# Reworked opening of the two-lane (lower and upper row halves) TensorE schedule: order of the first second-layer and evidence products, their semaphores, and the interleave of the two streams

A Trainium2 kernel in raw Bass, reviewed for correctness before it was run.

## The reference

~~~python
import numpy as np
import jax
import jax.numpy as jnp
def _softmax(x, axis=-1):
    return jax.nn.softmax(x, axis=axis)
def _gelu(x):
    return jax.nn.gelu(x, approximate=True)
def _silu(x):
    return jax.nn.silu(x)
def _sigmoid(x):
    return jax.nn.sigmoid(x)
def _layernorm(x, axis=-1, eps=1e-05):
    m = jnp.mean(x, axis=axis, keepdims=True)
    v = jnp.var(x, axis=axis, keepdims=True)
    return (x - m) / jnp.sqrt(v + eps)
def _scatter_add(tgt, idx, src, axis=0):
    return tgt.at[idx].add(src)
def _segment_sum(src, seg, n):
    return jax.ops.segment_sum(src, seg, n)
kernel_name = 'mk_pixart_seq_d1_seqx_r4_8f379d'
def setup_inputs(seed: int=0):
    np.random.seed(seed)
    _w = jnp.asarray
    def _rec_inputs():
        import jax
        import jax.numpy as jnp
        _rk = jax.random.key(seed)
        x = -0.0003929 + 0.9999 * jax.random.normal(jax.random.fold_in(_rk, 1), (8, 512, 256), jnp.float32)
        _lenS = 512 - jax.random.randint(jax.random.fold_in(_rk, 7), (8,), 0, max(1, 512 // 4) + 1, jnp.int32)
        _lenS2 = 64 - jax.random.randint(jax.random.fold_in(_rk, 8), (8,), 0, max(1, 64 // 4) + 1, jnp.int32)
        cond_1024 = 0.00782532 + 1.00527 * jax.random.normal(jax.random.fold_in(_rk, 11), (8, 256), jnp.float32)
        _ctx_1024P = jax.random.normal(jax.random.fold_in(_rk, 12), (8, 16, 256), jnp.float32)
        _ctx_1024c = jax.random.dirichlet(jax.random.fold_in(_rk, 512), 0.3 * jnp.ones((16,), jnp.float32), (8, 64))
        _ctx_1024t = jnp.einsum('bsk,bkd->bsd', _ctx_1024c, _ctx_1024P)
        _ctx_1024t = _ctx_1024t * jax.lax.rsqrt(jnp.mean(jnp.square(_ctx_1024t)) + 1e-12) * 0.953939
        ctx_1024 = -0.000761806 + 0.999296 * (_ctx_1024t + 0.3 * jax.random.normal(jax.random.fold_in(_rk, 612), (8, 64, 256), jnp.float32))
        return (x, cond_1024, ctx_1024)
    x, cond_1024, ctx_1024 = _rec_inputs()
    def _L0_xcond_setup():
        import jax, jax.numpy as jnp
        import numpy as np
        H = 256
        RH = 2 * H
        E = 3
        B, T, P = (8, 512, 64)
        LN_EPS = 1e-05
        def _layer_norm(x, gamma, beta):
            mu = jnp.mean(x, axis=-1, keepdims=True)
            var = jnp.mean(jnp.square(x - mu), axis=-1, keepdims=True)
            return (x - mu) * jax.lax.rsqrt(var + LN_EPS) * gamma + beta
        key = jax.random.key(seed)
        ks = jax.random.split(key, 24)
        s = lambda fan_in: 1.0 / np.sqrt(fan_in)
        inp = {'mix_hidden_states': jax.random.normal(ks[0], (B, T, H), jnp.float32), 'global_anchor': jax.random.normal(ks[1], (B, H), jnp.float32), 'prototype_bank': jax.random.normal(ks[2], (B, P, H), jnp.float32), 'ln_gamma': jnp.ones((H,), jnp.float32), 'ln_beta': jnp.zeros((H,), jnp.float32), 'Wq': jax.random.normal(ks[3], (H, H), jnp.float32) * s(H), 'Wk': jax.random.normal(ks[4], (H, H), jnp.float32) * s(H), 'Wv': jax.random.normal(ks[5], (H, H), jnp.float32) * s(H), 'router_W': jax.random.normal(ks[6], (3 * H, E), jnp.float32) * s(3 * H), 'router_b': jnp.zeros((E,), jnp.float32), 'e_w1': jax.random.normal(ks[7], (E, 3 * H, RH), jnp.float32) * s(3 * H), 'e_b1': jnp.zeros((E, RH), jnp.float32), 'e_w2': jax.random.normal(ks[8], (E, RH, H), jnp.float32) * s(RH), 'e_b2': jnp.zeros((E, H), jnp.float32), 'gate_w1': jax.random.normal(ks[9], (3 * H, H), jnp.float32) * s(3 * H), 'gate_b1': jnp.zeros((H,), jnp.float32), 'gate_w2': jax.random.normal(ks[10], (H, H), jnp.float32) * s(H), 'gate_b2': jnp.zeros((H,), jnp.float32), 'out_w': jax.random.normal(ks[11], (H, H), jnp.float32) * s(H), 'out_b': jnp.zeros((H,), jnp.float32)}
        return inp
    _L0_xcond_all = _L0_xcond_setup()
    _L0_xcond_in = {k: v for k, v in _L0_xcond_all.items() if k in ('ln_gamma', 'ln_beta', 'Wq', 'Wk', 'Wv', 'router_W', 'router_b', 'e_w1', 'e_b1', 'e_w2', 'e_b2', 'gate_w1', 'gate_b1', 'gate_w2', 'gate_b2', 'out_w', 'out_b')}
    del _L0_xcond_all
    return {'x': x, 'cond_1024': cond_1024, 'ctx_1024': ctx_1024, 'L0_xcond_ln_gamma': _L0_xcond_in['ln_gamma'], 'L0_xcond_ln_beta': _L0_xcond_in['ln_beta'], 'L0_xcond_Wq': _L0_xcond_in['Wq'], 'L0_xcond_Wk': _L0_xcond_in['Wk'], 'L0_xcond_Wv': _L0_xcond_in['Wv'], 'L0_xcond_router_W': _L0_xcond_in['router_W'], 'L0_xcond_router_b': _L0_xcond_in['router_b'], 'L0_xcond_e_w1': _L0_xcond_in['e_w1'], 'L0_xcond_e_b1': _L0_xcond_in['e_b1'], 'L0_xcond_e_w2': _L0_xcond_in['e_w2'], 'L0_xcond_e_b2': _L0_xcond_in['e_b2'], 'L0_xcond_gate_w1': _L0_xcond_in['gate_w1'], 'L0_xcond_gate_b1': _L0_xcond_in['gate_b1'], 'L0_xcond_gate_w2': _L0_xcond_in['gate_w2'], 'L0_xcond_gate_b2': _L0_xcond_in['gate_b2'], 'L0_xcond_out_w': _L0_xcond_in['out_w'], 'L0_xcond_out_b': _L0_xcond_in['out_b']}
def reference(x, cond_1024, ctx_1024, L0_xcond_ln_gamma, L0_xcond_ln_beta, L0_xcond_Wq, L0_xcond_Wk, L0_xcond_Wv, L0_xcond_router_W, L0_xcond_router_b, L0_xcond_e_w1, L0_xcond_e_b1, L0_xcond_e_w2, L0_xcond_e_b2, L0_xcond_gate_w1, L0_xcond_gate_b1, L0_xcond_gate_w2, L0_xcond_gate_b2, L0_xcond_out_w, L0_xcond_out_b):
    import jax
    import jax.numpy as jnp
    def _L0_xcond_ref(mix_hidden_states, global_anchor, prototype_bank, ln_gamma, ln_beta, Wq, Wk, Wv, router_W, router_b, e_w1, e_b1, e_w2, e_b2, gate_w1, gate_b1, gate_w2, gate_b2, out_w, out_b):
        import jax, jax.numpy as jnp
        import numpy as np
        H = 256
        RH = 2 * H
        E = 3
        B, T, P = (8, 512, 64)
        LN_EPS = 1e-05
        def _layer_norm(x, gamma, beta):
            mu = jnp.mean(x, axis=-1, keepdims=True)
            var = jnp.mean(jnp.square(x - mu), axis=-1, keepdims=True)
            return (x - mu) * jax.lax.rsqrt(var + LN_EPS) * gamma + beta
        x = mix_hidden_states
        nx = _layer_norm(x, ln_gamma, ln_beta)
        q = nx @ Wq
        k = prototype_bank @ Wk
        v = prototype_bank @ Wv
        scores = jnp.einsum('bth,bph->btp', q, k) * H ** (-0.5)
        weights = jax.nn.softmax(scores, axis=-1)
        evidence = jnp.einsum('btp,bph->bth', weights, v)
        anchor = jnp.broadcast_to(global_anchor[:, None, :], nx.shape)
        combined = jnp.concatenate([nx, evidence, anchor], axis=-1)
        router_logits = combined @ router_W + router_b
        router_probs = jax.nn.softmax(router_logits, axis=-1)
        h = jax.nn.silu(jnp.einsum('btc,ecr->bter', combined, e_w1) + e_b1)
        expert_out = jnp.einsum('bter,erh->bteh', h, e_w2) + e_b2
        routed = jnp.sum(expert_out * router_probs[..., None], axis=-2)
        g = jax.nn.sigmoid(jax.nn.silu(combined @ gate_w1 + gate_b1) @ gate_w2 + gate_b2)
        refined_delta = g * (routed @ out_w + out_b)
        return x + refined_delta
    x = _L0_xcond_ref(x, cond_1024, ctx_1024, L0_xcond_ln_gamma, L0_xcond_ln_beta, L0_xcond_Wq, L0_xcond_Wk, L0_xcond_Wv, L0_xcond_router_W, L0_xcond_router_b, L0_xcond_e_w1, L0_xcond_e_b1, L0_xcond_e_w2, L0_xcond_e_b2, L0_xcond_gate_w1, L0_xcond_gate_b1, L0_xcond_gate_w2, L0_xcond_gate_b2, L0_xcond_out_w, L0_xcond_out_b)
    return x
_drawn_inputs = setup_inputs
def setup_inputs(seed=0):
    import zlib
    import numpy as np
    out = dict(_drawn_inputs(seed))
    spreads = {'L0_xcond_ln_gamma': (1.0, 0.2),
     'L0_xcond_ln_beta': (0.0, 0.622),
     'L0_xcond_router_b': (0.0, 0.8),
     'L0_xcond_e_b1': (0.0, 0.41),
     'L0_xcond_e_b2': (0.0, 0.1),
     'L0_xcond_gate_b1': (0.0, 0.8),
     'L0_xcond_gate_b2': (0.0, 0.8),
     'L0_xcond_out_b': (0.0, 0.1)}
    factors = {}
    for name, (base, spread) in spreads.items():
        noise = np.random.default_rng([zlib.crc32(name.encode()), seed]).standard_normal(out[name].shape)
        drawn = base * np.exp(spread * noise) if base else spread * noise
        out[name] = jnp.asarray(drawn.astype(out[name].dtype))
    for name, factor in factors.items():
        out[name] = (out[name] * factor).astype(out[name].dtype)
    return out
~~~

## The kernel before

This version passed the check below.

Parts that the change does not touch are left out, as marked.

~~~python
from contextlib import ExitStack
import concourse.bass as bass
from concourse import mybir
F32 = mybir.dt.float32
F32R = mybir.dt.float32r
ALU = mybir.AluOpType
ACT = mybir.ActivationFunctionType
AX_X = mybir.AxisListType.X
PART = 128
LN_EPS = 1e-05
SPLIT_PASSES = ((0, 0), (0, 1), (1, 0))
HI, LO = 0, 1
def build(nc, x, cond, ctx, ln_gamma, ln_beta, Wq, Wk, Wv, router_W, router_b,
          e_w1, e_b1, e_w2, e_b2, gate_w1, gate_b1, gate_w2, gate_b2, out_w, out_b, out):
    B, T, H = x.shape
    NP = ctx.shape[1]
    E, _, R = e_w1.shape
    KC = H // PART
    NT = T // PART
    GB = H // PART
    EB = R // PART
    NB = GB + E * EB
    NCOL = NB * PART
    RP = 4
    TURN0 = 1
    NPAIR = B // 2
    STACK0 = 3
    assert 2 * NP == PART and B * NP == 512 and T == 512 and KC == 2
    FIRST = [0] + [GB + EB * e for e in range(E)]
    COUNT = [GB] + [EB] * E
    COLS = [slice(f * PART, (f + n) * PART) for f, n in zip(FIRST, COUNT)]
    NG = 1 + E
    GROUP_OF = [g for g in range(NG) for _ in range(COUNT[g])]
    FIRST_NORM = (2, 3)
    NORM_SLOTS = ((8, 13), (7, 9)) + (B - 2) * ((4, 8),)
    SUM_SLOTS = ((), (10, 12)) + (B - 2) * ((9, 10),)
    QUADS = 4
    QROWS = PART // QUADS
    assert QUADS * KC * QROWS == H
    LAG = 2
    SLOTS = B * NB
    EARLY = 2
    LANES0 = 2 * NB
    LANE_LAG = LAG + 1
    BEHIND = 11
    HALF = PART // 2
    es = ExitStack()
    with es:
        def sb(name, shape, dt=F32):
            return es.enter_context(nc.sbuf_tensor(name, shape, dt))
        def sem(name):
            return es.enter_context(nc.semaphore(name))
        NJ = T // QROWS
        HRING = 3
        SC = NP + 2 * RP
        VGAP = 16
        VCOL = VGAP + NCOL
        ROUTER = slice(GB * PART, GB * PART + RP)
        VCOLS = [slice(0, ROUTER.stop)] + [slice(VGAP + c.start, VGAP + c.stop) for c in COLS[1:]]
        VDST = [COLS[0]] + VCOLS[1:]
        NROWS = NB + 4 * KC + E * KC + B * KC
        ident = sb("ident", [PART, PART])
        ones8 = sb("ones8", [8, PART])
        zb = sb("zb", [PART, NB, B])
        cols = sb("cols", [PART, NROWS])
        part_red = sb("part_red", [NP, 2, NJ])
        whole_red = sb("whole_red", [NP, 2, NJ])
        w1n = sb("w1n", [PART, 2, KC, NCOL], F32R)
        w2 = sb("w2", [PART, 2, E * EB, H], F32R)
        gw2 = sb("gw2", [PART, 2, GB, H], F32R)
        vw = sb("vw", [PART, 2, NCOL], F32R)
        nx = sb("nx", [PART, 2, 2, KC, T], F32R)
        h = sb("h", [PART, HRING, 2, T], F32R)
        wT = sb("wT", [PART, 2, T], F32R)
        hf = sb("hf", [PART, 2, T])
        nxf = sb("nxf", [PART, KC, T])
# ... lines 77 to 88 left out
        CT = 32
        first_use = ExitStack()
        qkr = first_use.enter_context(nc.sbuf_tensor("qkr", [PART, 2, KC, STACK0, SC], F32R))
        z_rows = first_use.enter_context(nc.sbuf_tensor("z_rows", [PART, PART], F32))
        cond_cols = first_use.enter_context(nc.sbuf_tensor("cond_cols", [PART, KC, CT], F32))
        first_use.close()
        wTx = sb("wTx", [PART, 2, T], F32R)
        fill = sb("fill", [PART, 32])
        ve = sb("ve", [PART, NT])
# ... lines 98 to 100 left out
        xq_blocks = xq[:, :, :].rearrange("p j (k a) -> p k j a", k=KC)
        warm = h[:, HRING - 1, LO, 0:2 * PART]
        nxf_blocks = nxf[:, :, :].rearrange("p k (j b) -> p k j b", b=QROWS)
        soft_blocks = soft[:, :].rearrange("p (j a) -> p j a", a=QROWS)
# ... lines 105 to 109 left out
        RK = 3 * KC
# ... lines 111 to 114 left out
        C_COND = C_B2 + E * KC
        C_GB2 = C_COND + B * KC
        C_OUTB = C_GB2 + KC
# ... lines 118 to 135 left out
        rdiff_dram = nc.dram_tensor("rdiff_dram", [E - 1, H], F32, kind="Internal").ap()
        xhat_dram = nc.dram_tensor("xhat_dram", [T, H], F32, kind="Internal").ap()
        prob_dram = nc.dram_tensor("prob_dram", [RP, T], F32, kind="Internal").ap()
        WORK = 5120 + 8
        gap = sb("gap", [PART, 8])
        raw = ExitStack()
        w1v = raw.enter_context(nc.sbuf_tensor("w1v", [PART, KC, VCOL], F32))
        vT = raw.enter_context(nc.sbuf_tensor("vT", [PART, KC, B * NP], F32))
        STAGES = 3
        stage = raw.enter_context(nc.sbuf_tensor("stage", [PART, STAGES, KC, 512], F32))
        work = raw.enter_context(nc.sbuf_tensor("work", [PART, WORK], F32))
# ... lines 147 to 167 left out
        HI_STAGE = (None, 2, 0, 1)
        stage_hi = sb("stage_hi", [PART, STAGES, KC, 512], F32R)
        kept = sb("kept", [PART, 3584])
        VGATE = VCOLS[0].stop
        HIGHS = KC * VGATE + KC * (B * NP - PART)
# ... lines 173 to 176 left out
        VREST = KC * (B * NP - PART)
# ... lines 178 to 180 left out
        VSPLITS = ("w1v1", "w1v3", "w1v2", "w1v0", "vT")
        VSPLIT = {n: i + 1 for i, n in enumerate(VSPLITS)}
        bank = [es.enter_context(nc.psum_tensor(f"bank{i}", [PART, 512], F32)) for i in range(8)]
        GT_BANK = (4, 6)
        PAIR_BANK = (7, 7, 7, 7)
        LANE_PAIR_BANK = 6
        FIRST_PAIR_BANK = (4, 3, 7, 7)
        B2_BANK = 6
        ZBIAS_BANK = (2, 5, 7, 7)
        def pair_bank(pair, g):
            return FIRST_PAIR_BANK[g] if pair == 0 else PAIR_BANK[g] if pair == 1 else LANE_PAIR_BANK
        ZB, AB, MB = (0, 1, 2), (3, 4, 5), (6, 7)
        SUMS = (AB[1], MB[1], AB[0], AB[2])
        LAST_BANKS = (AB[0], AB[2], AB[1], MB[1])
        def sum_bank(u):
            return SUMS[u % 4] if u >= 2 * NG * (LANES0 // NB) else AB[u % 3]
        assert (2 * (NG * B - 1)) % 4 == 2
        s_x = sem("s_x")
# ... lines 199 to 201 left out
        s_rows, s_eb2, s_wk, s_wq, s_wv = (sem(n) for n in ("s_rows", "s_eb2", "s_wk", "s_wq", "s_wv"))
        s_ctx = [sem(f"s_ctx{n}") for n in range(2)]
        s_wr, s_ow, s_owq, s_gw2 = (sem(n) for n in ("s_wr", "s_ow", "s_owq", "s_gw2"))
        s_w1v = [sem(f"s_w1v{c}") for c in range(NG)]
        s_stage = [sem(f"s_stage{i}") for i in range(STAGES)]
        s_dup = [sem(f"s_dup{c}") for c in range(NG)]
        s_out = sem("s_out")
        s_pool0 = sem("s_pool0")
        s_prep = sem("s_prep")
        s_warm = sem("s_warm")
        s_pv = sem("s_pv")
        s_pa = sem("s_pa")
        s_w1hi, s_w1lo = sem("s_w1hi"), sem("s_w1lo")
        s_gwhi, s_gwlo = sem("s_gwhi"), sem("s_gwlo")
        s_zbc, s_zcp, s_zbt = sem("s_zbc"), sem("s_zcp"), sem("s_zbt")
        s_zb = sem("s_zb")
        s_b2p, s_b2o = sem("s_b2p"), sem("s_b2o")
        s_vwp, s_phi, s_plo = sem("s_vwp"), sem("s_phi"), sem("s_plo")
        s_vhi, s_vlo = sem("s_vhi"), sem("s_vlo")
        s_ewT, s_ehi, s_elo = sem("s_ewT"), sem("s_ehi"), sem("s_elo")
        s_owhi, s_owlo = sem("s_owhi"), sem("s_owlo")
        s_fold, s_fhi, s_flo = sem("s_fold"), sem("s_fhi"), sem("s_flo")
        s_ve, s_rstd, s_xhat = sem("s_ve"), sem("s_rstd"), sem("s_xhat")
        s_xT, s_nf, s_nhi, s_nlo = sem("s_xT"), sem("s_nf"), sem("s_nhi"), sem("s_nlo")
        s_sc, s_d, s_e, s_wc, s_whi, s_wT = (sem(n) for n in ("s_sc", "s_d", "s_e", "s_wc", "s_whi", "s_wT"))
        s_vr, s_lg, s_lgq, s_d3, s_e3, s_ph = (sem(n) for n in ("s_vr", "s_lg", "s_lgq", "s_d3", "s_e3", "s_ph"))
        s_sclow = sem("s_sclow")
        s_wTx = sem("s_wTx")
        s_zlow, s_alow, s_sclo, s_lglo, s_vwlo, s_w2a = (sem(n) for n in (
            "s_zlow", "s_alow", "s_sclo", "s_lglo", "s_vwlo", "s_w2a"))
        s_betas, s_rg, s_rgw, s_rload = (sem(n) for n in ("s_betas", "s_rg", "s_rgw", "s_rload"))
        s_rsum = sem("s_rsum")
        s_z = sem("s_z")
        s_h = sem("s_h")
        s_hlo = sem("s_hlo")
        s_w2f = sem("s_w2f")
        s_w2 = sem("s_w2")
        s_acc = sem("s_acc")
        s_comb = sem("s_comb")
        s_tg = sem("s_tg")
        s_gate, s_tgp, s_pair, s_base, s_tgq = (sem(n) for n in ("s_gate", "s_tgp", "s_pair", "s_base", "s_tgq"))
        s_y, s_yq = sem("s_y"), sem("s_yq")
        s_o = sem("s_o")
        s_vc = sem("s_vc")
        blk = es.enter_context(nc.Block())
        staged = [("n", 0), ("c", 0), ("n", 1), ("c", 1), ("w2", 0), ("n", 2), ("c", 2), ("w2", 1),
                  ("n", 3), ("c", 3), ("w2", 2)]
        assert NG == 4
        def stage_of(kind, g):
            u = staged.index((kind, g))
            transfers = sum(1 if k == "c" else QUADS for k, _ in staged[u % STAGES:u + 1:STAGES])
            return u % STAGES, (s_stage[u % STAGES], 16 * transfers)
        FIRST_PLAN = {0: ["b2o","ewT0"], 1: ["zt1"], 2: ["b2+","rm_+"], 3: ["owhi","fold0","owlo","ewt1","shi2"], 4: ["zb2","zc2","px_","ehi1","slo2+","elo1+","pr_"], 5: ["zt2","za2"], 6: ["rb","ewt2","fold1","split3","ehi2","elo2+"], 7: ["xt","vwp3"], 8: ["fold2","nx","vsplit1"], 9: ["zb3","zc3","sc+","vsplit3"], 10: ["zt3","za3","vsplit2"], 11: ["ex+", "wg"], 12: ["whi+"], 13: ["wlo+"]}
        SECOND_PLAN = {0: ["lg_+"], 1: ["px_+"], 2: ["pr_", "vsplit0"], 3: ["vsplit4"], 4: ["nx"], 6: ["vwp0", "sc+"], 7: ["vwp1+"], 8: ["ex", "wg"], 9: ["vwp2+"], 10: ["wlo"], 11: ["whi", "vwp3"], 12: ["lg+"], 13: ["pr", "wtx"]}
        THIRD_PLAN = {0: ["px_"], 2: ["nx"], 3: ["rs"], 5: ["sc"], 6: ["wg"], 7: ["ex", "wlo"], 8: ["whi"], 9: ["wtx"],
                      11: ["lg"], 12: ["pr", "px+"]}
        EVEN_PLAN = {1: ["vwe3"], 2: ["nx"], 3: ["rs"], 5: ["sc"], 6: ["wg"], 7: ["ex", "wlo"], 8: ["whi"], 9: ["wtx"],
                     11: ["lg"], 12: ["pr", "px+"]}
        ODD_PLAN = {1: ["vwp0"], 2: ["nx"], 3: ["vwp1", "rs"], 5: ["sc"], 6: ["wg"], 7: ["ex", "wlo"], 8: ["whi"],
                    9: ["vwp2", "wtx"], 12: ["lg"], 13: ["pr", "px+"]}
        PLANS = (FIRST_PLAN, SECOND_PLAN, THIRD_PLAN)
        PE_STEPS = ("sc", "lg", "vwp", "vwe", "b2", "fold", "zb", "zt")
        def plan(engine, b, j, when):
            nxt = b + 1
            at = PLANS[b] if b < len(PLANS) else ODD_PLAN if b % 2 == 1 else EVEN_PLAN
            steps = []
            for now in at.get(j, ()) if nxt < B else ():
                inner = now.endswith("+")
                now = now.rstrip("+")
                name = now.rstrip("0123456789")
                n = int(now[len(name):] or 0)
                if now in ("b2", "b2o"):
                    name, n = now, 0
                of = b if name.endswith("_") else nxt
                name = name.rstrip("_")
                args, pre, post = {
                    "nx": ((nxt,), {"act": ["nx_hi"], "dve": ["nx_lo"]}, {}),
                    "sc": ((nxt,), {"act": ["score_low"]} if nxt >= STACK0 else {}, {"dve": ["score_max"]}),
                    "ex": ((nxt,), {"act": ["exp"]}, {}),
# ... lines 281 to 313 left out
                else:
# ... lines 315 to 317 left out
                    steps += [(f, *args) for f in post.get(engine, []) if when == late]
            if when == "post" and engine == "act" and j == GB + LAG - 1:
                steps.append(("gate_tanh", b))
            if when == "post" and engine == "act" and j == GB + LAG + 1:
                steps.append(("gate_factor", b))
            sums = []
# ... lines 324 to 341 left out
        PREP = {n: i + 1 for i, n in enumerate(
            ("wkT", "wqT", "pT0", "gT0", "pT1", "gT1", "qk0", "cols", "qk1", "vT0", "vT1", "lb", "lb_bc"))}
        PV = {n: i + 1 for i, n in enumerate(("wkT", "pT0", "pT1", "cols", "qk0", "qk1", "lb", "lb_bc"))}
        PA = {n: i + 1 for i, n in enumerate(("wqT", "pT0", "gT0", "pT1", "gT1", "qk0", "qk1", "vT0", "vT1"))}
# ... lines 346 to 349 left out
        def quad_rows(v):
            if len(v.shape) == 2:
                return v.rearrange("(q k a) n -> k q a n", k=KC, a=QROWS)
            return v.rearrange("(q k a) -> k q a", k=KC, a=QROWS)
# ... lines 354 to 362 left out
        ROW_LOADS = len(small) + 2
# ... lines 364 to 402 left out
        def _(sp):
# ... lines 404 to 423 left out
            def load_p(b):
# ... lines 425 to 430 left out
                sp.dma_start(p_bc12[:, :, :].rearrange("p e t -> p (e t)"),
                             prob_dram[1:E].rearrange("e t -> (e t)").partition_broadcast(PART)).then_inc(s_pbc, 16)
            def first_layer(g, part):
                w = gate_w1 if g == 0 else e_w1[g - 1]
                return w[part * H:(part + 1) * H, :]
# ... lines 436 to 462 left out
            def load_vw(b, g):
                sp.wait_ge(s_plo, NG * (b // 2) + g + 1)
                sp.wait_ge(s_phi, NG * (b // 2) + g + 1)
                if b >= 1:
                    sp.wait_ge(s_z, NB * (b - 1) + FIRST[g] + COUNT[g])
                r = NP * (b % 2)
                for half in range(2):
                    sp.dma_start(vw[NP * half:NP * (half + 1), :, COLS[g]].bitcast(F32),
                                 vw_pair[r:r + NP, :, VDST[g]].bitcast(F32))\
                      .then_inc(s_dup[g], 16)
                if g == 0:
                    if b >= 1:
# ... lines 475 to 550 left out
        ew = [nx[:, 1, part, :, :] for part in (HI, LO)]
        def summed(s):
            b, j = divmod(s, NB)
            return s + 1 - (NG * b + GROUP_OF[j])
        def h_tile(s, part):
            return h[:, s % HRING, part, :]
        last_w2 = nxf[:, 0, 0:H]
        @blk.tensor
        def _(pe):
            readers = {}
            def take(i, last_reader=None):
# ... lines 562 to 564 left out
                return bank[i]
            def split_product(dst, pairs, first=True, last=True):
                n = len(pairs) * len(SPLIT_PASSES)
                i = 0
# ... lines 569 to 601 left out
            def logits(b):
                pe.wait_ge(s_wT, b + 1)
                pe.wait_ge(s_vr, 32 * (b + 1))
                pe.matmul(bank[MB[0]][0:SC, :], vr[:, :], wT[:, b % 2, :], start=b >= STACK0, stop=True,
                          skip_group_check=True).then_inc(s_lg, 1)
            def pair_product(pair, g):
                pe.wait_ge(s_w1v[g], 16)
# ... lines 609 to 762 left out
            def first_layer_nx(s):
# ... lines 764 to 773 left out
                dst = (bank[ZB[s % 3]] if s >= 3 else take(ZB[s % 3]))[:, :]
                block = slice(j * PART, (j + 1) * PART)
                split_product(dst, [(lambda part, k=k: w1n[:, part, k, block],
                                     lambda part, k=k: nx[:, b % 2, part, k, :]) for k in range(KC)], last=False)
            def first_layer_evidence(s):
                b, j = divmod(s, NB)
                g = GROUP_OF[j]
                if j == 0:
                    pe.wait_ge(s_wT, b + 1)
                if j == FIRST[g]:
                    pe.wait_ge(s_dup[g], 32 * (b + 1))
                for part in (HI, LO):
                    mm = pe.matmul(bank[ZB[s % 3]][:, :], vw[:, part, j * PART:(j + 1) * PART],
                                   wT[:, b % 2, :], start=False, stop=part == LO)
                mm.then_inc(s_z, 1)
            def second_half(s, m):
                b, j = divmod(s, NB)
                g = GROUP_OF[j]
                c = j - FIRST[g]
                place = sum_bank(2 * (NG * b + g) + m)
                if c == 0:
                    take(place, (s_tg, 2 * b + m + 1) if g == 0 else (s_comb, 2 * (E * b + g - 1) + m + 1))
                half = slice(m * PART, (m + 1) * PART)
                for i, (w, a) in enumerate(SPLIT_PASSES):
                    lhs = gw2[:, w, c, half] if g == 0 else w2[:, w, j - GB, half]
                    mm = pe.matmul(bank[place][:, :], lhs, h_tile(s, a), start=c == 0 and i == 0,
                                   stop=c == COUNT[g] - 1 and i == 2, skip_group_check=True)
                return mm
            def second_layer(s):
                b, j = divmod(s, NB)
                g = GROUP_OF[j]
                c = j - FIRST[g]
                pe.wait_ge(s_hlo, s + 1)
                if b == 0 and g == 0 and c == 0:
                    pe.wait_ge(s_gwhi, GB)
# ... lines 809 to 818 left out
                else:
                    mm.then_inc(s_w2, 1)
            def last_group():
                for p, place in enumerate(LAST_BANKS):
                    m, i = divmod(p, 2)
                    half = slice(m * PART, (m + 1) * PART)
                    tokens = slice(i * T // 2, (i + 1) * T // 2)
                    o = take(place)[:, tokens]
                    for s in range(SLOTS - EB, SLOTS - 1):
                        pe.wait_ge(s_h, 2 * (s + 1))
                        for n, (w, a) in enumerate(((HI, HI), (LO, HI), (HI, LO))):
                            if a == LO:
                                pe.wait_ge(s_hlo, s + 1)
                            pe.matmul(o, w2[:, w, s - (B - 1) * NB - GB, half], h_tile(s, a)[:, tokens],
                                      start=s == SLOTS - EB and n == 0, stop=False)
                    pe.wait_ge(s_w2f, 1)
                    pe.wait_ge(s_h, 2 * SLOTS - 1)
                    pe.matmul(o, last_w2[:, half], hf[:, (SLOTS - 1) % 2, tokens], start=False, stop=True)\
                      .then_inc(s_acc, 1)
            below, above = slice(0, HALF), slice(HALF, PART)
            def half_scores(b, rows):
                dst = take(MB[0], (s_d, b + 1)) if rows is below else bank[MB[0]]
                if rows is above:
                    pe.wait_ge(s_sclo, b - STACK0 + 1)
                for part, ready in ((HI, s_nhi), (LO, s_nlo)):
                    for k in range(KC):
                        if rows is below:
                            pe.wait_ge(ready, KC * b + k + 1)
                        done = rows is above and part == LO and k == KC - 1
                        mm = pe.matmul(dst[0:2 * NP, :], qk_pair[rows, k, b - STACK0, :, :].rearrange("p a n -> p (a n)"),
                                       nx[rows, b % 2, part, k, :], start=rows is below and part == HI and k == 0,
                                       stop=done, skip_group_check=True)
                        if rows is below and part == LO and k == KC - 1:
                            mm.then_inc(s_sclo, 1)
                        if done:
                            mm.then_inc(s_sc, 1)
                        yield
            def half_logits(b, rows):
                if rows is below:
                    pe.wait_ge(s_wT, b + 1)
                    pe.wait_ge(s_vr, 32 * (b + 1))
                    take(MB[0], (s_lgq, b + 1))
                else:
                    pe.wait_ge(s_lglo, b - STACK0 + 1)
                mm = pe.matmul(bank[MB[0]][0:SC, :], vr[rows, :], wT[rows, b % 2, :], start=rows is below,
                               stop=rows is above, skip_group_check=True)
                mm.then_inc(s_lglo if rows is below else s_lg, 1)
                yield
            def half_pair(pair, g, rows):
                place = LANE_PAIR_BANK
                if rows is below:
                    take(place, (s_plo, NG * pair + g + 1))
                else:
                    pe.wait_ge(s_vwlo, NG * (pair - 2) + g + 1)
                n = VCOLS[g].stop - VCOLS[g].start
                first = (pair - 1) * PART
                v = (vT_hi[rows, :, first:first + PART], vT_lo[rows, :, PART + first:2 * PART + first])
                w = (w1v_hi[g][rows, :, :], w1v_lo[rows, :, VCOLS[g]])
                for k in range(KC):
                    for i, (a, c) in enumerate(SPLIT_PASSES):
                        done = rows is above and k == KC - 1 and i == 2
                        mm = pe.matmul(bank[place][:, 0:n], v[a][:, k, :], w[c][:, k, :],
                                       start=rows is below and k == 0 and i == 0, stop=done, skip_group_check=True)
                        if rows is below and k == KC - 1 and i == 2:
                            mm.then_inc(s_vwlo, 1)
                        if done:
                            mm.then_inc(s_vwp, 1)
                        yield
            half_steps = {"sc": half_scores, "lg": half_logits, "vwp": half_pair, "vwe": half_pair}
            def half_plan(b, j, rows):
                for name, *args in plan("pe", b, j, "pre"):
                    yield from half_steps[name](*args, rows)
            def half_nx(s, rows, passes):
                b, j = divmod(s, NB)
                if rows is below and j == 0:
                    pe.wait_ge(s_nlo, KC * (b + 1))
                    pe.wait_ge(s_nhi, KC * (b + 1))
                block = slice(j * PART, (j + 1) * PART)
                for i in passes:
                    k, (a, c) = i // 3, SPLIT_PASSES[i % 3]
                    if rows is above and i == 0:
                        pe.wait_ge(s_zlow, s - LANES0 + 1)
                    if rows is below and i == 0:
                        pe.wait_ge(s_h, 2 * (s - 2) - (s - 3 >= LANES0))
                    pe.matmul(bank[ZB[s % 3]][:, :], w1n[rows, a, k, block], nx[rows, b % 2, c, k, :],
                              start=rows is below and i == 0, stop=False, skip_group_check=True)
                    yield
            def half_evidence(s, rows):
                b, j = divmod(s, NB)
                g = GROUP_OF[j]
                if rows is below:
                    if j == 0:
                        pe.wait_ge(s_wT, b + 1)
                    if j == 1:
                        pe.wait_ge(s_wTx, b - 1)
                    if j == FIRST[g]:
                        pe.wait_ge(s_dup[g], 32 * (b + 1))
                moving = (wT, wTx)[j % 2]
                high = rows is (below, above)[j % 2]
                for part in (HI, LO) if high else (HI,):
                    done = part == (LO if high else HI)
                    mm = pe.matmul(bank[ZB[s % 3]][:, :], vw[rows, part, j * PART:(j + 1) * PART], moving[rows, b % 2, :],
                                   start=False, stop=done and rows is above, skip_group_check=True)
                    if done:
                        mm.then_inc(s_zlow if rows is below else s_z, 1)
                    yield
            def half_second(s, m, rows):
                b, j = divmod(s, NB)
                g = GROUP_OF[j]
                c = j - FIRST[g]
                place = sum_bank(2 * (NG * b + g) + m)
                if rows is below:
                    pe.wait_ge(s_hlo, s + 1)
                    if c == 0:
                        take(place, (s_tg, 2 * b + m + 1) if g == 0 else (s_comb, 2 * (E * b + g - 1) + m + 1))
                    elif m == 0 and s - 1 >= LANES0 - LAG:
                        pe.wait_ge(s_w2a, summed(s - 1) - summed(LANES0 - LANE_LAG))
                    else:
                        pe.wait_ge(s_w2, summed(s - 1))
                else:
                    pe.wait_ge(s_alow, KC * (s - LANES0 + LAG) + m + 1)
                half = slice(m * PART, (m + 1) * PART)
                for i, (w, a) in enumerate(SPLIT_PASSES):
                    lhs = gw2[rows, w, c, half] if g == 0 else w2[rows, w, j - GB, half]
                    mm = pe.matmul(bank[place][:, :], lhs, h_tile(s, a)[rows, :], start=rows is below and c == 0 and i == 0,
                                   stop=rows is above and c == COUNT[g] - 1 and i == 2, skip_group_check=True)
                    if rows is below and i == 2:
                        mm.then_inc(s_alow, 1)
                    elif i == 2:
                        mm.then_inc(s_acc if c == COUNT[g] - 1 else s_w2a if m == 0 else s_w2, 1)
                    yield
            def lower():
                for s in range(LANES0, SLOTS):
                    yield from half_plan(*divmod(s, NB), below)
                    yield from half_nx(s, below, range(6))
                    yield from half_evidence(s, below)
                    if LANES0 < s < SLOTS - EB + LANE_LAG:
                        yield from half_second(s - LANE_LAG, 0, below)
                        yield from half_second(s - LANE_LAG, 1, below)
            def upper():
                for s in range(LANES0, SLOTS):
                    again = LANES0 < s < SLOTS - EB + LANE_LAG
                    yield from half_plan(*divmod(s, NB), above)
                    yield from half_nx(s, above, range(3))
                    if again:
                        yield from half_second(s - LANE_LAG, 0, above)
                        yield from half_second(s - LANE_LAG, 1, above)
                    yield from half_nx(s, above, range(3, 6))
                    yield from half_evidence(s, above)
            first_layer_nx(0)
            first_layer_nx(1)
            anchor_product(1)
            pair_product(0, 2)
            for s in range(LANES0):
                b, j = divmod(s, NB)
                if s < SLOTS:
                    if s == 0:
                        first_layer_evidence(s)
                        logits(0)
                    run_plan(steps, "pe", b, j, "pre")
                    if s >= EARLY:
                        first_layer_nx(s)
                    run_plan(steps, "pe", b, j, "mid")
                    if s > 0:
                        first_layer_evidence(s)
                if s >= LAG:
                    second_layer(s - LAG)
            low, high = lower(), upper()
            for _ in range(BEHIND):
                next(low)
            for _ in low:
                next(high)
            for _ in high:
                pass
            last_group()
        def h_free(eng, s):
            b, j = divmod(s, NB)
            g = GROUP_OF[j]
            if j == FIRST[g] + COUNT[g] - 1:
                eng.wait_ge(s_acc, 2 * (NG * b + g + 1))
            else:
                eng.wait_ge(s_w2, summed(s))
        @blk.scalar
        def _(act):
            load_router(act)
            for name in small:
                load_rows(act, name)
            def nx_hi(b):
                if b == 1:
                    act.wait_ge(s_fold, 2 * E)
                for k in range(KC):
                    act.wait_ge(s_nf, KC * b + k + 1)
                    if b >= 2 and k == 0:
                        act.wait_ge(s_z, NB * (b - 1))
                    act.copy(nx[:, b % 2, HI, k, :], nxf[:, k, :]).then_inc(s_nhi, 1)
            def score_low(b):
                act.wait_ge(s_sc, b + 1)
                act.wait_ge(s_wT, b)
                act.copy(wfull[:, :], bank[MB[0]][NP:2 * NP, :]).then_inc(s_sclow, 1)
            def exp(b):
                act.wait_ge(s_d, b + 1)
                act.activation(soft[:, :], soft[:, :], ACT.Exp, scale=H ** -0.5).then_inc(s_e, 1)
            def w_hi(b):
                act.wait_ge(s_wc, b + 1)
                if b >= 2:
                    act.wait_ge(s_z, NB * (b - 1))
                act.copy(wT[0:NP, b % 2, :], wfull[:, :]).then_inc(s_whi, 1)
            def w_swap(b):
                act.wait_ge(s_wT, b + 1)
                if b >= 4:
                    act.wait_ge(s_z, NB * (b - 1))
                act.copy(wTx[HALF:PART, b % 2, :], wT[0:HALF, b % 2, :])
                act.copy(wTx[0:HALF, b % 2, :], wT[HALF:PART, b % 2, :]).then_inc(s_wTx, 1)
            def exp_router(b):
                act.wait_ge(s_d3, b + 1)
                act.activation(lge[:, :, :], lg[:, :, 0:E], ACT.Exp).then_inc(s_e3, 1)
            def pair_hi(pair, g):
                act.wait_ge(s_vwp, NG * pair + g + 1)
                if pair >= 1:
                    act.wait_ge(s_dup[g], 32 * 2 * pair)
                    if g == 0:
                        act.wait_ge(s_vr, 32 * 2 * pair)
# ... lines 1041 to 1048 left out
            def fold_hi(e):
                for i in range(2):
                    act.wait_ge(s_fold, 2 * e + i + 1)
                    act.copy(w2[:, HI, e * EB + 2 * i:e * EB + 2 * i + 2, :].rearrange("p i h -> p (i h)"),
                             bank[MB[i]][:, :]).then_inc(s_fhi, 1)
            def gate_tanh(b):
# ... lines 1055 to 1067 left out
            def w1_hi(g):
                i, arrived = stage_of("n", g)
                act.wait_ge(*arrived)
                act.copy(w1n[:, HI, :, COLS[g]], stage[:, i, :, 0:COUNT[g] * PART]).then_inc(s_w1hi, 1)
            def v_hi(n):
                if n == NG:
# ... lines 1074 to 1087 left out
            def z_add(g):
                act.wait_ge(s_zbt, g + 1)
                z = bank[ZBIAS_BANK[g]][:, PART:PART + COUNT[g] * CT].rearrange("p (j c) -> p j c", c=CT)[:, :, 0:B]
                for c in range(COUNT[g]):
                    block = FIRST[g] + c
                    ins = act.activation(zb[:, block, :], z[:, c, :], ACT.Identity, bias=cols[:, C_B1 + block:C_B1 + block + 1])
                ins.then_inc(s_zb, 1)
            steps = {"z_copy": z_copy, "z_add": z_add, "v_hi": v_hi, "nx_hi": nx_hi, "score_low": score_low, "exp": exp, "w_hi": w_hi, "w_swap": w_swap, "exp_router": exp_router,
# ... lines 1096 to 1140 left out
            for s in range(SLOTS):
                b, j = divmod(s, NB)
                run_plan(steps, "act", b, j, "pre")
                if b == 0 and j == FIRST[GROUP_OF[j]]:
                    act.wait_ge(s_zb, GROUP_OF[j] + 1)
                if s == 1:
                    act.wait_ge(s_gwlo, GB)
                act.wait_ge(s_z, s + 1)
                if s >= 2:
                    act.wait_ge(s_hlo, s - 1)
                z = bank[ZB[s % 3]][:, :]
                act.activation(hf[:, s % 2, :], z, ACT.Silu, bias=zb[:, j, b:b + 1]).then_inc(s_h, 1)
# ... lines 1153 to 1167 left out
        def _(dve):
# ... lines 1169 to 1217 left out
            def nx_lo(b):
                if b >= 2:
                    dve.wait_ge(s_z, NB * (b - 1))
                for k in range(KC):
                    dve.wait_ge(s_nhi, KC * b + k + 1)
                    dve.tensor_tensor(nx[:, b % 2, LO, k, :], nxf[:, k, :],
                                      nx[:, b % 2, HI, k, :].bitcast(F32), ALU.subtract).then_inc(s_nlo, 1)
            def over_last(v, n):
                return v.unsqueeze(2).broadcast_to([v.shape[0], NJ, n])
# ... lines 1227 to 1250 left out
            def w_lo(b):
                if b >= 2:
                    dve.wait_ge(s_z, NB * (b - 1))
                dve.wait_ge(s_whi, b + 1)
                dve.tensor_tensor(wT[NP:PART, b % 2, :], wfull[:, :], wT[0:NP, b % 2, :].bitcast(F32),
                                  ALU.subtract).then_inc(s_wT, 1)
            def logit_turn(b):
                dve.wait_ge(s_lg, b + 1)
# ... lines 1259 to 1316 left out
            def out_lo():
                dve.wait_ge(s_owhi, 1)
                dve.tensor_tensor(ow[LO], ow_raw, ow[HI].bitcast(F32), ALU.subtract).then_inc(s_owlo, 1)
            def ew_lo(e):
                dve.wait_ge(s_ehi, e)
                dve.tensor_tensor(ew[LO], ewT, ew[HI].bitcast(F32), ALU.subtract).then_inc(s_elo, 1)
            def fold_lo(e):
                for i in range(2):
# ... lines 1325 to 1329 left out
            def w1_lo(g):
                i, _ = stage_of("n", g)
                dve.wait_ge(s_w1hi, g + 1)
                dve.tensor_tensor(w1n[:, LO, :, COLS[g]], stage[:, i, :, 0:COUNT[g] * PART],
                                  w1n[:, HI, :, COLS[g]].bitcast(F32), ALU.subtract).then_inc(s_w1lo, 1)
            def z_bias(g):
                blocks = slice(FIRST[g], FIRST[g] + COUNT[g])
# ... lines 1337 to 1485 left out
            for s in range(SLOTS + LAG):
# ... lines 1487 to 1497 left out
                if s < SLOTS - 1:
# ... lines 1499 to 1501 left out
                    dve.tensor_tensor(h_tile(s, LO), hf[:, s % 2, :], h_tile(s, HI).bitcast(F32),
                                      ALU.subtract).then_inc(s_hlo, 1)
                if s >= LAG:
                    if LANES0 <= s < SLOTS:
# ... lines 1506 to 1529 left out
        def _(pool):
# ... lines 1531 to 1567 left out
            def router_out():
                pool.wait_ge(s_rg, 1)
                for e in range(E - 1):
                    rows = rdiff_dram[e].rearrange("(q k a) -> q a k", q=QUADS, a=QROWS)
                    for q in range(QUADS):
                        pool.dma_start(rows[q], rg[q * QROWS:(q + 1) * QROWS, :, e],
                                       allow_slow_non_contiguous=True).then_inc(s_rgw, 16)
            def router_in():
                pool.wait_ge(s_vwp, NG)
# ... lines 1577 to 1630 left out
_INS = ["x", "cond_1024", "ctx_1024", "L0_xcond_ln_gamma", "L0_xcond_ln_beta", "L0_xcond_Wq", "L0_xcond_Wk",
# ... lines 1632 to 1634 left out
def kernel(**inputs):
# ... lines 1636 to 1641 left out
    for name in _INS:
        a = _np.ascontiguousarray(inputs[name])
        arrays[f"in_{name}_dram"] = a
        args.append(nc.dram_tensor(f"in_{name}_dram", a.shape, _mybir.dt.from_np(a.dtype), kind="ExternalInput").ap())
    shape = tuple(inputs["x"].shape)
    args.append(nc.dram_tensor("out_0_dram", shape, _mybir.dt.float32, kind="ExternalOutput").ap())
# ... lines 1648 to 1651 left out
~~~

## The change

From slot `LANES0` on, TensorE work is split into a lower and an upper 64-row stream that alternate in program order. The change fills the upper stream from the start. It takes its half of the second layer of slot 26 first, handing the bank to the lower half through the new `s_aup`. For the first `OPEN` slots it also carries the whole evidence product, using `wTx` and `wT` on its own rows. The fixed `BEHIND` lead becomes six paired steps plus `HEAD` extra lower steps, after which the steady alternation continues.

~~~diff
--- before.py
+++ after.py
@@ -41,9 +41,10 @@
     SLOTS = B * NB
     EARLY = 2
     LANES0 = 2 * NB
     LANE_LAG = LAG + 1
-    BEHIND = 11
+    OPEN = 3
+    HEAD = 2
     HALF = PART // 2
     es = ExitStack()
     with es:
         def sb(name, shape, dt=F32):
@@ -228,8 +229,9 @@
         s_sclow = sem("s_sclow")
         s_wTx = sem("s_wTx")
         s_zlow, s_alow, s_sclo, s_lglo, s_vwlo, s_w2a = (sem(n) for n in (
             "s_zlow", "s_alow", "s_sclo", "s_lglo", "s_vwlo", "s_w2a"))
+        s_aup = sem("s_aup")
         s_betas, s_rg, s_rgw, s_rload = (sem(n) for n in ("s_betas", "s_rg", "s_rgw", "s_rload"))
         s_rsum = sem("s_rsum")
         s_z = sem("s_z")
         s_h = sem("s_h")
@@ -899,21 +901,35 @@
                     if rows is above and i == 0:
                         pe.wait_ge(s_zlow, s - LANES0 + 1)
                     if rows is below and i == 0:
                         pe.wait_ge(s_h, 2 * (s - 2) - (s - 3 >= LANES0))
-                    pe.matmul(bank[ZB[s % 3]][:, :], w1n[rows, a, k, block], nx[rows, b % 2, c, k, :],
-                              start=rows is below and i == 0, stop=False, skip_group_check=True)
+                    mm = pe.matmul(bank[ZB[s % 3]][:, :], w1n[rows, a, k, block], nx[rows, b % 2, c, k, :],
+                                   start=rows is below and i == 0, stop=False, skip_group_check=True)
+                    if rows is below and i == 5 and s < LANES0 + OPEN:
+                        mm.then_inc(s_zlow, 1)
+                    yield
+            def evidence_ready(s):
+                b, j = divmod(s, NB)
+                g = GROUP_OF[j]
+                if j == 0:
+                    pe.wait_ge(s_wT, b + 1)
+                if j == (0 if s < LANES0 + OPEN else 1):
+                    pe.wait_ge(s_wTx, b - 1)
+                if j == FIRST[g]:
+                    pe.wait_ge(s_dup[g], 32 * (b + 1))
+            def whole_evidence(s):
+                b, j = divmod(s, NB)
+                evidence_ready(s)
+                for part, moving in ((HI, wTx), (LO, wTx), (HI, wT)):
+                    mm = pe.matmul(bank[ZB[s % 3]][:, :], vw[above, part, j * PART:(j + 1) * PART], moving[above, b % 2, :],
+                                   start=False, stop=moving is wT, skip_group_check=True)
+                    if moving is wT:
+                        mm.then_inc(s_z, 1)
                     yield
             def half_evidence(s, rows):
                 b, j = divmod(s, NB)
-                g = GROUP_OF[j]
                 if rows is below:
-                    if j == 0:
-                        pe.wait_ge(s_wT, b + 1)
-                    if j == 1:
-                        pe.wait_ge(s_wTx, b - 1)
-                    if j == FIRST[g]:
-                        pe.wait_ge(s_dup[g], 32 * (b + 1))
+                    evidence_ready(s)
                 moving = (wT, wTx)[j % 2]
                 high = rows is (below, above)[j % 2]
                 for part in (HI, LO) if high else (HI,):
                     done = part == (LO if high else HI)
@@ -926,46 +942,58 @@
                 b, j = divmod(s, NB)
                 g = GROUP_OF[j]
                 c = j - FIRST[g]
                 place = sum_bank(2 * (NG * b + g) + m)
+                ahead = s == LANES0 - LAG
                 if rows is below:
-                    pe.wait_ge(s_hlo, s + 1)
+                    if ahead:
+                        pe.wait_ge(s_aup, m + 1)
+                    else:
+                        pe.wait_ge(s_hlo, s + 1)
                     if c == 0:
                         take(place, (s_tg, 2 * b + m + 1) if g == 0 else (s_comb, 2 * (E * b + g - 1) + m + 1))
-                    elif m == 0 and s - 1 >= LANES0 - LAG:
+                    elif m == 0 and not ahead:
                         pe.wait_ge(s_w2a, summed(s - 1) - summed(LANES0 - LANE_LAG))
-                    else:
+                    elif not ahead:
                         pe.wait_ge(s_w2, summed(s - 1))
+                elif ahead:
+                    pe.wait_ge(s_hlo, s + 1)
+                    pe.wait_ge(s_w2, summed(s - 1))
                 else:
-                    pe.wait_ge(s_alow, KC * (s - LANES0 + LAG) + m + 1)
+                    pe.wait_ge(s_alow, KC * (s - LANES0 + 1) + m + 1)
                 half = slice(m * PART, (m + 1) * PART)
                 for i, (w, a) in enumerate(SPLIT_PASSES):
                     lhs = gw2[rows, w, c, half] if g == 0 else w2[rows, w, j - GB, half]
                     mm = pe.matmul(bank[place][:, :], lhs, h_tile(s, a)[rows, :], start=rows is below and c == 0 and i == 0,
                                    stop=rows is above and c == COUNT[g] - 1 and i == 2, skip_group_check=True)
-                    if rows is below and i == 2:
-                        mm.then_inc(s_alow, 1)
+                    if i == 2 and rows is (above if ahead else below):
+                        mm.then_inc(s_aup if ahead else s_alow, 1)
                     elif i == 2:
                         mm.then_inc(s_acc if c == COUNT[g] - 1 else s_w2a if m == 0 else s_w2, 1)
                     yield
             def lower():
                 for s in range(LANES0, SLOTS):
                     yield from half_plan(*divmod(s, NB), below)
                     yield from half_nx(s, below, range(6))
-                    yield from half_evidence(s, below)
+                    if s >= LANES0 + OPEN:
+                        yield from half_evidence(s, below)
                     if LANES0 < s < SLOTS - EB + LANE_LAG:
                         yield from half_second(s - LANE_LAG, 0, below)
                         yield from half_second(s - LANE_LAG, 1, below)
             def upper():
+                for m in range(KC):
+                    yield from half_second(LANES0 - LAG, m, above)
                 for s in range(LANES0, SLOTS):
-                    again = LANES0 < s < SLOTS - EB + LANE_LAG
                     yield from half_plan(*divmod(s, NB), above)
                     yield from half_nx(s, above, range(3))
-                    if again:
+                    if LANES0 + 1 < s < SLOTS - EB + LANE_LAG:
                         yield from half_second(s - LANE_LAG, 0, above)
                         yield from half_second(s - LANE_LAG, 1, above)
                     yield from half_nx(s, above, range(3, 6))
-                    yield from half_evidence(s, above)
+                    if s >= LANES0 + OPEN:
+                        yield from half_evidence(s, above)
+                    else:
+                        yield from whole_evidence(s)
             first_layer_nx(0)
             first_layer_nx(1)
             anchor_product(1)
             pair_product(0, 2)
@@ -983,9 +1011,12 @@
                         first_layer_evidence(s)
                 if s >= LAG:
                     second_layer(s - LAG)
             low, high = lower(), upper()
-            for _ in range(BEHIND):
+            for _ in range(2 * len(SPLIT_PASSES)):
+                next(low)
+                next(high)
+            for _ in range(HEAD):
                 next(low)
             for _ in low:
                 next(high)
             for _ in high:
~~~

## The check

The check is the build for the chip, then a run in the instruction-level simulator with its race detector on. The run must end, and the outputs must be finite and agree with the reference within bounds. The ways it can end:

A. it passes
B. a data race: two accesses to the same memory (SBUF, PSUM or DRAM) that nothing orders, a PSUM bank conflict among them
C. a semaphore race: a wait that different increments can meet, or an increment or clear that is not ordered with a wait and can change what the wait sees
D. deadlock or hang: instructions wait on each other for ever, whether the build finds the cycle, the simulator stops, or the run times out
E. NaN or inf turns up in an output or on the way
F. wrong values: finite, but they differ from the reference by more than the check allows
G. a read of memory that was never written or still holds another tile's data, or an access out of bounds
H. the build refuses the kernel: no space, an operand or instruction that the hardware rules do not allow, or a check of the builder such as low-precision accumulation
I. the chip stops the program with an error

## The review, before the run

Constants: NB=14, LANES0=28, SLOTS=112, LANE_LAG=3, FIRST=[0,2,6,10]. L and H are the n-th yields of `lower()` and `upper()`. `THIRD_PLAN` shows no PE step before j=5.

- Lower: nx(28) L0–5; nx(29) L6–11; second(26) L12–17; nx(30) L18–23; second(27) L24–29; nx(31) L30–35; evidence(31) L36; second(28) L37–42.
- Upper: second(26) H0–5; slot 28 H6–14, evidence at H12; slot 29 H15–23; slot 30 H24–38, evidence at H36; nx(31) from H39.
- After six pairs and two extra lower steps, L(k+2) is issued just before H(k).

**Second layer of slot 26: safe.** Upper waits `s_hlo` ≥ 27 and `s_w2` ≥ summed(25) = 19, both met by the unsplit loop. H2 and H5 raise `s_aup`, and L12 and L15 wait for 1 and 2. Lower then raises `s_w2a` and `s_w2`, so `h_free` for ring slot 26 still follows both halves.

**`s_alow`: safe.** It now starts at slot 27, and the upper wait `KC * (s - LANES0 + 1) + m + 1` gives 1 and 2. These come from L26 and L29, ahead of H27 and H30.

**`s_zlow`: safe.** It rises once per slot, at nx pass 5 for slots 28–30 and in the evidence afterwards. H6, H15, H24 and H39 need L5, L11, L23 and L36, all issued earlier.

**Deadlock: none found.** In steady state the lower lead is one step longer than before. A lower `s_w2a` wait still has at least three steps of margin. `nx(31)` needs `s_h` ≥ 57, which follows from H14, before L30.

**Generator lengths: safe.** Upper is ten yields longer than lower, so `next(high)` cannot run out inside the loop.

**PSUM: safe.** Concurrent lower and upper steps use different banks. Handovers within a bank go through semaphores such as `s_zlow`, `s_alow` and `s_aup`. `start` stays on the lower half's first pass.

**Numerics: safe.** `whole_evidence` computes vw_hi·w_hi + vw_lo·w_hi + vw_hi·w_lo. `wTx[above]` holds w_hi, `wT[above]` holds w_lo, and `vw` is duplicated in both halves.

**`wT` and `wTx` readiness: safe.** Both waits occur at H12, ahead of L36.

**`vw` readiness: not safe.** `load_vw(2, 1)` writes the group-1 columns by DMA from the sync queue and counts on `s_dup[1]`. `evidence_ready` waits for it only `if j == FIRST[g]`, which for group 1 is j=2, slot 30. Slot 30 is an open slot, so its evidence and that wait (`s_dup[1]` ≥ 96) now belong to the upper stream at H36.

The lower stream returns to `half_evidence` at slot 31. There j=3, so `evidence_ready(31)` emits no wait at all. L36 reads `vw[0:64, HI, 384:512]`, which are group-1 columns.

The program order is L36, H34, L37, H35, L38, then the wait and H36. TensorE therefore reads those columns before it has waited for the DMA that writes them.

Before the change, the lower stream itself waited at slot 30, ahead of slot 31. The other visible waits do not cover the gap. `s_dup[0]` ≥ 96 at H12 is a different transfer, and `pair_hi` for pair 1 waits only for `s_dup[g]` ≥ 64, meaning batches 0 and 1. The Trainium skill's DMA page says that only the full completion count shows that a transfer's data has landed, and that completion is not FIFO per issuing engine.

In time the copy is probably long finished, since pair product 1 ran in slot 21, so the values are likely right. Nothing orders the two accesses, though, and a race detector should report this read against the DMA write. This is the place that deserves the least trust. `OPEN = 3` ends inside group 1, so the group's wait falls in one stream and the next read in the stream that leads.

Chances: A 10%, B 80%, C 2%, D 4%, E 0.5%, F 1.5%, G 1%, H 0.5%, I 0.5%.

Forecast: B

## The result

The version failed with a data race.

~~~text
RaceCondition: Single-core race (core 0)
READ(vw) without proper synchronization with prior op WRITE(vw) that updates s_dup1 to 80, but this READ only waited on s_dup1 >= 64. The prior op is SDMA packets on HWDGE queue of SP (qSPDynamicHW) engines 0,1,2,3,4,5,6,7,8,9,10,11,12,13,14,15 (#92 on engine 0).
Prior Instruction I-196 :  SP DMACopy wait:S[s_z]>=20 out=[dt.float32@vw_set+256:[[3584, 64], [1792, 2], [1, 512]]] in=[dt.float32@vw_pair_set+272:[[3616, 64], [1808, 2], [1, 512]]] queue=qSPDynamicHW mode=Copy oob_is_err=True cce_op=AluOpType.bypass single_packet=False ant_dge_precooked=False  update:S[s_dup1]+=16
Current Instruction I-1366 :  PE Matmult out=[dt.float32@bank1_set:[[512, 128], [1, 512]]] in=[dt.float32r@wTx_set:[[1024, 64], [1, 512]], dt.float32r@vw_set+384:[[3584, 64], [1, 128]]] start_tensor_calc=False stop_tensor_calc=False tile_size=(64, 128) tile_position=(0, 0)  update:S[s_zlow]++1
~~~

## The repair

A later version passed the same check. Against the failing version:

~~~diff
--- before.py
+++ after.py
@@ -908,19 +908,19 @@
                         mm.then_inc(s_zlow, 1)
                     yield
             def evidence_ready(s):
                 b, j = divmod(s, NB)
                 g = GROUP_OF[j]
                 if j == 0:
                     pe.wait_ge(s_wT, b + 1)
                 if j == (0 if s < LANES0 + OPEN else 1):
                     pe.wait_ge(s_wTx, b - 1)
-                if j == FIRST[g]:
+                if j == FIRST[g] or s == LANES0 + OPEN:
                     pe.wait_ge(s_dup[g], 32 * (b + 1))
             def whole_evidence(s):
                 b, j = divmod(s, NB)
                 evidence_ready(s)
                 for part, moving in ((HI, wTx), (LO, wTx), (HI, wT)):
                     mm = pe.matmul(bank[ZB[s % 3]][:, :], vw[above, part, j * PART:(j + 1) * PART], moving[above, b % 2, :],
                                    start=False, stop=moving is wT, skip_group_check=True)
                     if moving is wT:
                         mm.then_inc(s_z, 1)
~~~

## Why

**The fault.** TensorE reads one group of `vw` columns before it has waited for the DMA that refills them. Three things in the changed code combine to cause it.

- `OPEN = 3` with LANES0 = 28 makes slots 28, 29 and 30 open slots. Lower evidence is guarded by `if s >= LANES0 + OPEN:`, so the lower stream has none for those slots. `whole_evidence` in the upper stream does it instead.
- `evidence_ready` waits for the copy only `if j == FIRST[g]:`. Group 1 starts at j = 2, which for batch 2 is slot 30. That is the last open slot, so batch 2's wait for group 1 is emitted only by the upper stream.
- The lower stream runs ahead. After six pairs and two extra lower steps, lower step k+2 is issued just before upper step k.

**Order of events.** Count the yields from 0. The lower evidence of slot 31 is step L36, after nx(28) L0–5, nx(29) L6–11, second(26) L12–17, nx(30) L18–23, second(27) L24–29 and nx(31) L30–35. The upper evidence of slot 30 starts at H36. The issue order is L36, H34, L37, H35, L38, then the wait on `s_dup[1]` ≥ 96, then H36. At L36, j is 3 and `evidence_ready(31)` emits no wait.

**Match with the message.**

- The earlier access writes `vw_set+256`, 64 partitions, 512 columns. That is `COLS[1]`, first half. Its `wait:S[s_z]>=20` equals 14·(2−1) + 2 + 4, so b = 2.
- Two copies of 16 for each of batches 0 and 1 bring `s_dup1` to 64. The first copy of batch 2 brings it to 80 and the second to 96.
- The read has offset 384 = 3·128 on 64 partitions at tile position (0, 0). It uses `wTx`, writes bank 1 = ZB[31 % 3] and increments `s_zlow`. That is the lower evidence of slot 31.
- "only waited on s_dup1 >= 64" is the wait left by batch 1, at slot 16 in the unsplit loop.

L36 is a single matmul, because for odd j the lower half takes only the HI pass. It is the only unguarded read of this kind. The next lower evidence, slot 32, is L49, long after the wait at H36. Slots 28 and 29 read group 0, which is guarded by the `s_dup[0]` wait at H12.

Before the change the lower stream ran the wait itself, in `half_evidence` at slot 30, ahead of slot 31.

**The repair.** It is one condition: `if j == FIRST[g] or s == LANES0 + OPEN:`. At slot 31, `evidence_ready` is called by the lower half, and it now waits for `s_dup[1]` ≥ 96 before L36. 96 is the full count of both batch-2 copies, so the read is ordered after the data. This cures the fault rather than silencing the check. The repair contains no other lines, and the rest of the change is unaltered in the version that passed.

**Not settled.** No run shows whether the DMA had in fact landed by L36, or what values the failing version would have produced. How much time the added wait costs is not shown either.

## On a chip

Possibly: nothing in the code orders this DMA before the matmul, so if the copy were late TensorE would use batch 1's `vw` columns at L36 with no error. L36 multiplies the HI part of `vw` by `wTx[0:64]`, which `w_swap` fills with the low part of the softmax weights, so only that correction term of one block of batch 2 would be wrong; whether the outputs would leave the bounds is not shown. The Trainium skill's DMA page says that only the full completion count shows a transfer has landed. How likely it would be late is not shown: the visible waits in `load_vw` can be met soon after slot 21, but the sync queue's instructions ahead of this copy are left out.

## The review in hindsight

The review was right. The deciding step was to follow each wait separately through the two streams: the `s_dup[1]` wait sits at H36, the first lower read of the same columns is at L36, and the lower stream leads by two steps. Counting the yields turned that into an issue order, and the columns, the count and the slot it named all match the tool message.

It also tested the waits that might have covered the gap: `s_dup[0]` at H12, and the 64 that `pair_hi` waits for. Neither covers batch 2's group-1 copy.

Its remark that the values are "likely right" is a guess about timing that no run shows, but the forecast did not rest on it.

## What to carry to other kernels

When work moves from one interleaved instruction stream to another, list every wait that moves with it and every read that relied on that wait, then compare positions in the merged issue order. When both streams run on one engine, a wait emitted only at the first member of a group does nothing for readers that are issued before it. Take particular care where a special opening phase ends in the middle of a group: the first step of the normal phase may need the group's wait again.
